# A change to a kernel

A Trainium2 kernel in raw Bass. Each change is traced through the code before it is run; then its result is given, and at the end why.

## The inputs

From the reference program:

~~~python
kernel_name = 'mk_xattn_seq_d1_seqx_r4_ac4c1b'
_drawn_inputs = setup_inputs
def setup_inputs(seed: int=0):
    np.random.seed(seed)
    _w = jnp.asarray
    def _rec_inputs():
        import jax
        import jax.numpy as jnp
        _rk = jax.random.key(seed)
        x = -0.0002928 + 1 * jax.random.normal(jax.random.fold_in(_rk, 1), (8, 256, 256), jnp.float32)
        _lenS = 256 - jax.random.randint(jax.random.fold_in(_rk, 7), (8,), 0, max(1, 256 // 4) + 1, jnp.int32)
        _lenS2 = 256 - jax.random.randint(jax.random.fold_in(_rk, 8), (8,), 0, max(1, 256 // 4) + 1, jnp.int32)
        _ctx_768P = jax.random.normal(jax.random.fold_in(_rk, 11), (8, 16, 192), jnp.float32)
        _ctx_768c = jax.random.dirichlet(jax.random.fold_in(_rk, 511), 0.3 * jnp.ones((16,), jnp.float32), (8, 256))
        _ctx_768t = jnp.einsum('bsk,bkd->bsd', _ctx_768c, _ctx_768P)
        _ctx_768t = _ctx_768t * jax.lax.rsqrt(jnp.mean(jnp.square(_ctx_768t)) + 1e-12) * 0.953939
        ctx_768 = 2.09791e-05 + 1.00001 * (_ctx_768t + 0.3 * jax.random.normal(jax.random.fold_in(_rk, 611), (8, 256, 192), jnp.float32))
        return (x, ctx_768)
    x, ctx_768 = _rec_inputs()
    def _L0_xattn_setup():
        import jax, jax.numpy as jnp
        import numpy as np
        D_Q, D_CTX, N_HEADS, HEAD_DIM = (256, 192, 16, 64)
        INNER = N_HEADS * HEAD_DIM
        EPS = 1e-05
        def _layernorm(x, gamma, beta):
            mu = jnp.mean(x, axis=-1, keepdims=True)
            var = jnp.var(x, axis=-1, keepdims=True)
            return (x - mu) * jax.lax.rsqrt(var + EPS) * gamma + beta
        key = jax.random.key(seed)
        ks = jax.random.split(key, 8)
        B, NQ, NC = (4, 256, 256)
        s_q = 1.0 / np.sqrt(D_Q)
        s_c = 1.0 / np.sqrt(D_CTX)
        s_i = 1.0 / np.sqrt(INNER)
        return {'x': jax.random.normal(ks[0], (B, NQ, D_Q), jnp.float32), 'context': jax.random.normal(ks[1], (B, NC, D_CTX), jnp.float32), 'Wq': jax.random.normal(ks[2], (D_Q, INNER), jnp.float32) * s_q, 'Wk': jax.random.normal(ks[3], (D_CTX, INNER), jnp.float32) * s_c, 'Wv': jax.random.normal(ks[4], (D_CTX, INNER), jnp.float32) * s_c, 'Wo': jax.random.normal(ks[5], (INNER, D_Q), jnp.float32) * s_i, 'bo': jnp.zeros((D_Q,), jnp.float32), 'gamma': jnp.ones((D_Q,), jnp.float32), 'beta': jnp.zeros((D_Q,), jnp.float32)}
    _L0_xattn_all = _L0_xattn_setup()
    _L0_xattn_in = {k: v for k, v in _L0_xattn_all.items() if k in ('Wq', 'Wk', 'Wv', 'Wo', 'bo', 'gamma', 'beta')}
    del _L0_xattn_all
    return {'x': x, 'ctx_768': ctx_768, 'L0_xattn_Wq': _L0_xattn_in['Wq'], 'L0_xattn_Wk': _L0_xattn_in['Wk'], 'L0_xattn_Wv': _L0_xattn_in['Wv'], 'L0_xattn_Wo': _L0_xattn_in['Wo'], 'L0_xattn_bo': _L0_xattn_in['bo'], 'L0_xattn_gamma': _L0_xattn_in['gamma'], 'L0_xattn_beta': _L0_xattn_in['beta']}
def setup_inputs(seed=0):
    import zlib
    import numpy as np
    out = dict(_drawn_inputs(seed))
    spreads = {'L0_xattn_bo': (0.0, 0.1), 'L0_xattn_gamma': (1.0, 0.2), 'L0_xattn_beta': (0.0, 0.309)}
    factors = {}
    for name, (base, spread) in spreads.items():
        noise = np.random.default_rng([zlib.crc32(name.encode()), seed]).standard_normal(out[name].shape)
        drawn = base * np.exp(spread * noise) if base else spread * noise
        out[name] = jnp.asarray(drawn.astype(out[name].dtype))
    for name, factor in factors.items():
        out[name] = (out[name] * factor).astype(out[name].dtype)
    return out
~~~

## The kernel

This version passes the check below. Parts that the changes do not touch are left out, as marked.

~~~python
import concourse.bass as bass
from concourse import mybir
from contextlib import ExitStack
def cross_attention_block(nc, x, ctx_in, w_q, w_k, w_v, w_o, b_o, gamma, beta, out):
    fp32 = mybir.dt.float32
    fp32r = mybir.dt.float32r
    ALU = mybir.AluOpType
    ACT = mybir.ActivationFunctionType
    AX = mybir.AxisListType.X
    P = 128
    SEQS, ROWS, D = x.shape
    D_CTX = ctx_in.shape[2]
    INNER = w_q.shape[1]
    HEAD = 64
    HALF = P // 2
    PAIRS = INNER // P
    RT = ROWS // P
    DT = D // P
    EPS = 1e-5
    SCALE = HEAD ** -0.5
    GROUP = 4
    BATCH = 2
    HEADS = 2 * BATCH
    PER_SEQ = PAIRS // BATCH
    STEPS = SEQS * PER_SEQ
    LOOP_FROM, LOOP_STEPS, LOOPS = 2, 2 * PER_SEQ, 3
    LAST = STEPS + 2
    CT = 3
    CREST = D_CTX - P
    x_v = x.rearrange("b (r p) d -> b p r d", p=P)
    c_v = ctx_in.rearrange("b (r p) d -> b p r d", p=P)
# ... lines 32 to 52 stand in the diff
            return ctx.enter_context(nc.sbuf_tensor(name, shape, dt))
        def bank(name):
            return ctx.enter_context(nc.psum_tensor(name, [P, 512], fp32))
        def sem(name):
            return ctx.enter_context(nc.semaphore(name))
        w_raw = sb("w_raw", [P, TILES, INNER])
        w_hi = sb("w_hi", [P, TILES, INNER], fp32r)
        w_lo = sb("w_lo", [P, TILES, INNER], fp32r)
        ident = sb("ident", [P, P])
        gamma_c = sb("gamma_c", [P, DT])
        beta_c = sb("beta_c", [P, DT])
        bo_b = sb("bo_b", [P, D])
        neg_half = sb("neg_half", [P, RT])
        x_in = sb("x_in", [P, 2, RT, D])
        c_in = sb("c_in", [P, 2, RT, D_CTX])
        bn = sb("bn", [P, RT, 6])
        mean_var = sb("mean_var", [P, RT, 2])
        var_eps = sb("var_eps", [P, RT])
        rstd = sb("rstd", [P, RT])
        x_norm = sb("x_norm", [P, RT, D])
        x_bias = sb("x_bias", [P, 2, RT, D])
        h_full = sb("h_full", [P, DT, ROWS])
        h_hi = sb("h_hi", [P, 2, DT, ROWS], fp32r)
        h_lo = sb("h_lo", [P, 2, DT, ROWS], fp32r)
        c_t = sb("c_t", [P, 2, CT, ROWS], fp32r)
        qk_hi = sb("qk_hi", [P, BATCH, 2, ROWS], fp32r)
        qk_lo = sb("qk_lo", [P, BATCH, 2, ROWS], fp32r)
        v_sb = sb("v_sb", [P, 2, RT, GROUP * P])
        neg_max = sb("neg_max", [P, HEADS, RT])
        sums = sb("sums", [P, HEADS, RT])
        inv = sb("inv", [P, HEADS, RT])
        prob = sb("prob", [P, HEADS, RT, ROWS])
        prob_t = sb("prob_t", [P, HEADS, RT, ROWS])
        mix_hi = sb("mix_hi", [P, BATCH, ROWS], fp32r)
        mix_lo = sb("mix_lo", [P, BATCH, ROWS], fp32r)
        y_sb = sb("y_sb", [P, 2, RT, D])
        st_ps = [bank(f"st{e}_ps") for e in range(HEADS)]
        mix_ps = bank("mix_ps")
        o_ps = bank("o_ps")
        w0_ps = bank("w0_ps")
        w1_ps = bank("w1_ps")
        w_in = [sem(f"w_in{i}") for i in range(len(PIECES))]
        x_loaded = [sem("x_loaded0"), sem("x_loaded1")]
        c_loaded = [sem("c_loaded0"), sem("c_loaded1")]
        small_in = sem("small_in")
        bo_in = sem("bo_in")
        ident_zero = sem("ident_zero")
        consts_ready = sem("consts_ready")
        w_hi_ready = sem("w_hi_ready")
        w_lo_ready = sem("w_lo_ready")
        w_lo_pool_ready = sem("w_lo_pool_ready")
        stats_done = sem("stats_done")
        aggr_done = sem("aggr_done")
        var_ready = sem("var_ready")
        rstd_ready = sem("rstd_ready")
        x_norm_ready = sem("x_norm_ready")
        x_bias_ready = sem("x_bias_ready")
# ... lines 110 to 115 stand in the diff
        c_lo_ready = sem("c_lo_ready")
        projected = sem("projected")
        qk_hi_ready = sem("qk_hi_ready")
        qk_lo_ready = sem("qk_lo_ready")
        v_made = sem("v_made")
        v_ready = sem("v_ready")
        scores_made = sem("scores_made")
        max_ready = sem("max_ready")
        prob_ready = sem("prob_ready")
        inv_ready = sem("inv_ready")
        scaled = sem("scaled")
        turned = sem("turned")
        prob_t_ready = [sem("prob_t_ready_even"), sem("prob_t_ready_odd")]
        mixed = sem("mixed")
        mix_hi_ready = sem("mix_hi_ready")
        mix_lo_ready = sem("mix_lo_ready")
        o_added = sem("o_added")
        y_ready = sem("y_ready")
        y_free = [sem("y_free0"), sem("y_free1")]
        block = ctx.enter_context(nc.Block())
        def of_seq(u, offset, first=0):
            b, rest = divmod(u - offset, PER_SEQ)
            return b if rest == 0 and first <= b < SEQS else None
        def walk(engine, step):
            for u in range(-1, LOOP_FROM):
                step(u, lambda n: 0)
            with engine.Fori(0, LOOPS) as turn:
                for u in range(LOOP_FROM, LOOP_FROM + LOOP_STEPS):
                    step(u, lambda n: turn * n)
            for u in range(LOOP_FROM + LOOP_STEPS * LOOPS, LAST):
                step(u, lambda n: 0)
        def weights_ready(engine, n):
            engine.wait_ge(w_hi_ready, n)
            lo = sum(1 for piece in LO_VECTOR if piece < n)
            if lo:
                engine.wait_ge(w_lo_ready, lo)
# ... lines 152 to 158 stand in the diff
                return n if isinstance(n, int) else sp.snap(n)
            def load_weight(n):
                i, c0, c1 = PIECES[n]
                dst = w_raw[:, i, c0:c1]
                if i in (Q0, Q0 + 1):
                    sp.dma_start(dst, w_q[(i - Q0) * P:(i - Q0 + 1) * P, c0:c1])\
                        .then_inc(w_in[n], 16)
                elif i < O0:
                    w = w_k if i < Q0 else w_v
                    if i in (K0, V0):
                        sp.dma_start(dst, w[0:P, c0:c1]).then_inc(w_in[n], 16)
                    else:
                        for half in range(2):
                            sp.dma_start(w_raw[half * HALF:(half + 1) * HALF, i, c0:c1],
                                         w[P:D_CTX, c0:c1]).then_inc(w_in[n], 16)
                else:
                    first = ((i - O0) * GROUP + c0 // D) * P
# ... lines 176 to 187 left out
            for n in range(10, len(PIECES)):
                load_weight(n)
            def step(u, turns):
                b = of_seq(u, LOAD, 2)
                if b is not None:
# ... lines 193 to 198 left out
                b = of_seq(u, PUT)
                if b is not None:
                    sequence, added = number(b + turns(2)), number(b + 1 + turns(2))
                    sp.wait_ge(y_ready, added)
                    sp.dma_start(y_v[sequence], y_sb[:, b % 2, :, :]).then_inc(y_free[b % 2], 16)
            walk(sp, step)
            for k in range(2):
                sp.wait_ge(y_free[k], 16 * (SEQS // 2 + 1))
        @block.gpsimd
        def _(pool):
            pool.dma_start(gamma_c[:, :], gamma.rearrange("(t p) -> p t", p=P),
                           allow_slow_non_contiguous=True).then_inc(small_in, 16)
            pool.dma_start(beta_c[:, :], beta.rearrange("(t p) -> p t", p=P),
                           allow_slow_non_contiguous=True).then_inc(small_in, 16)
            nc.gpsimd.memset(ident[:, :], 0.0).then_inc(ident_zero, 1)
            nc.gpsimd.memset(neg_half[:, :], -0.5).then_inc(ident_zero, 1)
            pool.wait_ge(ident_zero, 2)
# ... lines 216 to 222 stand in the diff
                nc.gpsimd.tensor_tensor(w_lo[:, i, c0:c1], w_raw[:, i, c0:c1],
                                        w_hi[:, i, c0:c1].bitcast(fp32), ALU.subtract)\
                    .then_inc(w_lo_pool_ready, 1)
            def deviation(b):
                pool.wait_ge(var_ready, b + 1)
                nc.gpsimd.tensor_tensor(rstd[:, :], var_eps[:, :], neg_half[:, :], ALU.pow)\
                    .then_inc(rstd_ready, 1)
            def bias(b):
                for r in range(RT):
                    last = nc.gpsimd.tensor_tensor(x_bias[:, b % 2, r, :], x_in[:, b % 2, r, :],
# ... lines 233 to 242 stand in the diff
                    deviation(b)
                if 0 <= u < STEPS:
                    for e in range(HEADS):
                        pool.wait_ge(inv_ready, HEADS * u + e + 1)
                        for r in range(RT):
                            last = nc.gpsimd.tensor_scalar(prob[:, e, r, :], prob[:, e, r, :],
                                                           inv[:, e, r:r + 1], SCALE,
                                                           ALU.mult, ALU.mult)
# ... lines 251 to 259 stand in the diff
                                                ALU.subtract).then_inc(h_lo_ready, 1)
                    if b >= 2:
                        pool.wait_ge(y_ready, b - 1)
                    pool.wait_ge(x_norm_ready, b + 1)
                    bias(b)
            for u in range(-1, LAST):
                step(u, lambda n: 0)
        @block.scalar
        def _(act):
            act.dma_start(c_in[:, 0, :, :], c_v[0]).then_inc(c_loaded[0], 16)
            def weight_hi(n):
                i, c0, c1 = PIECES[n]
                act.wait_ge(w_in[n], 32 if i in (K0 + 1, V0 + 1) else 16)
                nc.scalar.activation(w_hi[:, i, c0:c1], w_raw[:, i, c0:c1], ACT.Copy)\
                    .then_inc(w_hi_ready, 1)
            def context_hi(b, ps):
                nc.scalar.activation(c_t[:, b % 2, 0, :], ps[:, 0:ROWS], ACT.Copy)
                nc.scalar.activation(c_t[HALF:P, b % 2, 1, :], ps[HALF:P, ROWS:2 * ROWS], ACT.Copy)\
                    .then_inc(c_hi_ready, 1)
            def hidden(b, ps):
                for d in range(DT):
                    last = nc.scalar.activation(h_full[:, d, :], ps[:, d * ROWS:(d + 1) * ROWS],
# ... lines 282 to 301 stand in the diff
                    context_hi(b, w1_ps)
                b = of_seq(u, SPLIT_H, 1)
                if b is not None:
                    act.wait_ge(h_lo_ready, DT * b + turns(4))
                    act.wait_ge(x_turned, b + 1 + turns(2))
                    hidden(b, w1_ps)
                def probabilities(e):
                    if 0 <= u < STEPS:
                        act.wait_ge(max_ready, HEADS * u + e + 1 + turns(32))
                        for r in range(RT):
                            last = nc.scalar.activation(prob[:, e, r, :],
                                                        st_ps[e][:, r * ROWS:(r + 1) * ROWS],
                                                        ACT.Exp, bias=neg_max[:, e, r:r + 1],
                                                        accum_out=sums[:, e, r:r + 1])
                        last.then_inc(prob_ready, 1)
                def keys_hi(a):
                    t = BATCH * u + BATCH + a
                    if t < BATCH * STEPS:
                        act.wait_ge(projected, t + 1 + turns(16))
# ... lines 321 to 327 stand in the diff
                    nc.scalar.activation(mix_hi[:, :, :].rearrange("p a b -> p (a b)"),
# ... lines 329 to 336 stand in the diff
                    if u >= 1:
                        act.wait_ge(mixed, u + turns(8))
                    for e in range(0, HEADS, 2):
                        act.wait_ge(turned, HEADS * u + e + 1 + turns(32))
# ... lines 341 to 346 stand in the diff
            for k in range(2):
                nc.vector.memset(y_sb[:, k, :, :], 0.0).then_inc(y_free[k], 16)
            def weight_lo(n):
                i, c0, c1 = PIECES[n]
                dve.wait_ge(w_hi_ready, n + 1)
                nc.vector.tensor_tensor(w_lo[:, i, c0:c1], w_raw[:, i, c0:c1],
                                        w_hi[:, i, c0:c1].bitcast(fp32), ALU.subtract)\
                    .then_inc(w_lo_ready, 1)
            def statistics(b, turns):
                k = b % 2
                dve.wait_ge(x_loaded[k], 16 * (b // 2 + 1) + turns(16))
                for r in range(RT):
                    last = nc.vector.bn_stats(bn[:, r, :], x_in[:, k, r, :])
                last.then_inc(stats_done, 1)
                dve.wait_ge(stats_done, b + 1 + turns(2))
                nc.vector.memset(var_eps[:, :], 0.0)
                for r in range(RT):
                    last = nc.vector.bn_aggr(mean_var[:, r, :], bn[:, r, :])
                last.then_inc(aggr_done, 1)
                dve.wait_ge(aggr_done, b + 1 + turns(2))
                nc.vector.tensor_scalar(var_eps[:, :], mean_var[:, :, 1], EPS, None, ALU.add)\
                    .then_inc(var_ready, 1)
            def norm(b, turns):
                dve.wait_ge(rstd_ready, b + 1 + turns(2))
                for r in range(RT):
                    last = nc.vector.tensor_scalar(x_norm[:, r, :], x_in[:, b % 2, r, :],
                                                   mean_var[:, r, 0:1], rstd[:, r:r + 1],
                                                   ALU.subtract, ALU.mult)
                last.then_inc(x_norm_ready, 1)
            def context_lo(b, ps, turns):
                dve.wait_ge(c_hi_ready, b + 1 + turns(2))
                nc.vector.tensor_tensor(c_t[:, b % 2, 2, :], ps[:, 0:ROWS],
                                        c_t[:, b % 2, 0, :].bitcast(fp32), ALU.subtract)
                nc.vector.tensor_tensor(c_t[0:HALF, b % 2, 1, :], ps[HALF:P, ROWS:2 * ROWS],
# ... lines 381 to 397 stand in the diff
                    k = b % 2
                    dve.wait_ge(y_free[k], 16 * (b // 2 + 1) + turns(16))
                    dve.wait_ge(x_bias_ready, b + 1 + turns(2))
                    dve.wait_ge(o_added, PER_SEQ * (b + 1) + turns(8))
                    nc.vector.tensor_tensor(y_sb[:, k, :, :].rearrange("p a b -> p (a b)"),
                                            o_ps[:, :],
                                            x_bias[:, k, :, :].rearrange("p a b -> p (a b)"),
                                            ALU.add).then_inc(y_ready, 1)
                def maximum(e):
                    if 0 <= u < STEPS:
                        dve.wait_ge(scores_made, HEADS * u + e + 1 + turns(32))
                        nc.vector.tensor_reduce(neg_max[:, e, :],
                                                st_ps[e][:, :].rearrange("p (r j) -> p r j", r=RT),
                                                AX, ALU.max, negate=True).then_inc(max_ready, 1)
                def inverse(e):
                    if 0 <= u < STEPS:
                        dve.wait_ge(prob_ready, HEADS * u + e + 1 + turns(32))
                        nc.vector.reciprocal(inv[:, e, :], sums[:, e, :]).then_inc(inv_ready, 1)
                def keys_lo(a):
                    t = BATCH * u + BATCH + a
                    if t < BATCH * STEPS:
                        dve.wait_ge(qk_hi_ready, t + 1 + turns(16))
                        nc.vector.tensor_tensor(qk_lo[:, a, :, :].rearrange("p a b -> p (a b)"),
                                                (w0_ps, w1_ps)[a][:, :],
                                                qk_hi[:, a, :, :].rearrange("p a b -> p (a b)")
                                                .bitcast(fp32), ALU.subtract)\
                            .then_inc(qk_lo_ready, 1)
                maximum(0)
                maximum(1)
                b = of_seq(u, SPLIT_C, 1)
                if b is not None:
                    context_lo(b, w1_ps, turns)
                maximum(2)
# ... lines 431 to 436 stand in the diff
                                            mix_ps[:, :],
                                            mix_hi[:, :, :].rearrange("p a b -> p (a b)")
# ... lines 439 to 450 stand in the diff
                for n in LO_VECTOR_LATE.get(u, ()):
                    weight_lo(n)
                if 0 <= u < STEPS:
                    if u >= 1:
                        dve.wait_ge(mixed, u + turns(8))
                    for e in range(1, HEADS, 2):
                        dve.wait_ge(turned, HEADS * u + e + 1 + turns(32))
                        nc.vector.tensor_copy(prob_t[:, e, :, :].rearrange("p a b -> p (a b)"),
                                              st_ps[e][:, :]).then_inc(prob_t_ready[1], 1)
# ... lines 460 to 469 stand in the diff
            def context_products(first):
                tiles = ((0, 0), (1, 1), (0, 2))
                return [(w_hi, first + i, k) for i, k in tiles] + \
                       [(w_lo, first + i, k) for i, k in tiles[:2]]
            def keep_warm():
                for _ in range(WARM):
                    nc.tensor.transpose(o_ps[:, 0:P], ident[:, :], ident[:, :])
            def turn_c(b, ps):
                for d, first in enumerate((0, D_CTX - P)):
                    for r in range(RT):
                        last = nc.tensor.transpose(
# ... lines 481 to 491 stand in the diff
                for a in range(BATCH):
                    pe.wait_ge(qk_lo_ready, BATCH * u + a + 1 + turns(16))
                    if u >= 1:
                        for h in range(2):
                            pe.wait_ge(prob_t_ready[h], BATCH * (u - 1) + a + 1 + turns(16))
                    passes = ((qk_hi, qk_hi), (qk_hi, qk_lo), (qk_lo, qk_hi))
                    for r in range(RT):
                        for n, (q, key) in enumerate(passes):
                            for h in range(2):
                                own = slice(h * HALF, (h + 1) * HALF)
                                last = nc.tensor.matmul(
                                    st_ps[2 * a + h][:, r * ROWS:(r + 1) * ROWS],
                                    q[own, a, 1, r * P:(r + 1) * P], key[own, a, 0, :],
                                    start=n == 0, stop=n == len(passes) - 1)
                                if r == RT - 1 and n == len(passes) - 1:
                                    last.then_inc(scores_made, 1)
            def mix(w, turns):
                pe.wait_ge(v_ready, RT * (w // RT) + RT + turns(8))
                if w >= 1:
                    pe.wait_ge(mix_lo_ready, w + turns(8))
                for a in range(BATCH):
                    for h in range(2):
                        pe.wait_ge(prob_t_ready[h], BATCH * w + a + 1 + turns(16))
                    p = (BATCH * w + a) % GROUP
                    for j in range(RT):
                        for h in range(2):
                            last = nc.tensor.matmul(
                                mix_ps[h * HALF:(h + 1) * HALF, a * ROWS:(a + 1) * ROWS],
                                v_sb[:, w // RT % 2, j, p * P + h * HALF:p * P + (h + 1) * HALF],
# ... lines 521 to 549 stand in the diff
                    weights_ready(pe, FOR_O[w])
                if s == 0 and b >= 1:
                    pe.wait_ge(y_ready, b + turns(2))
                pe.wait_ge(mix_lo_ready, w + 1 + turns(8))
                for a in range(BATCH):
                    o, cols = divmod(BATCH * s + a, GROUP)
                    cols = slice(cols * D, (cols + 1) * D)
                    for r in range(RT):
                        passes = ((mix_hi, w_hi), (mix_lo, w_hi), (mix_hi, w_lo))
                        for n, (m, wt) in enumerate(passes):
                            last = nc.tensor.matmul(
                                o_ps[:, r * D:(r + 1) * D], m[:, a, r * P:(r + 1) * P],
                                wt[:, O0 + o, cols], start=s == 0 and a == 0 and n == 0 and r == 0,
                                stop=s == PER_SEQ - 1 and a == BATCH - 1 and n == 2,
                                skip_group_check=True)
                last.then_inc(o_added, 1)
            def turn(u, turns):
                for e in range(HEADS):
                    pe.wait_ge(scaled, HEADS * u + e + 1 + turns(32))
                    for r in range(RT):
                        for j in range(RT):
                            last = nc.tensor.transpose(
                                st_ps[e][:, j * ROWS + r * P:j * ROWS + (r + 1) * P],
                                prob[:, e, r, j * P:(j + 1) * P], ident[:, :])
                    last.then_inc(turned, 1)
            def values(n, turns):
                g, j = divmod(n, RT)
# ... lines 577 to 583 stand in the diff
                                            w[:, i, half * PIECE:(half + 1) * PIECE],
                                            start=m == 0, stop=m == len(passes) - 1,
                                            skip_group_check=True)
                last.then_inc(v_made, 1)
            pe.wait_ge(consts_ready, 1)
            keep_warm()
            pe.wait_ge(c_loaded[0], 16)
# ... lines 591 to 598 stand in the diff
                if 1 <= u <= STEPS:
# ... lines 600 to 634 stand in the diff
_OUTS = [((8, 256, 256), "float32")]
def kernel(**inputs):
    import numpy as _np
    import concourse.bacc as _bacc
    from concourse import mybir as _mybir
    from concourse.bass_utils import run_bass_kernel_spmd as _run
    nc = _bacc.Bacc("TRN2", target_bir_lowering=False, num_devices=1)
    arrays, args = {}, []
    for name in _INS:
        a = _np.ascontiguousarray(inputs[name])
        arrays[f"in_{name}_dram"] = a
        args.append(nc.dram_tensor(f"in_{name}_dram", a.shape, _mybir.dt.from_np(a.dtype), kind="ExternalInput").ap())
    for i, (shape, dtype) in enumerate(_OUTS):
        dt = _mybir.dt.from_np(_np.dtype(dtype))
        args.append(nc.dram_tensor(f"out_{i}_dram", shape, dt, kind="ExternalOutput").ap())
    cross_attention_block(nc, *args)
    r = _run(nc, [arrays], core_ids=[0])
    return r.results[0]["out_0_dram"]
~~~

## The check

Each version is built for the chip and then run in the instruction-level simulator with its race detector on. The run must end, and the outputs must be finite and agree with the reference within bounds. A version can fail by a data race, a semaphore race, a deadlock, NaN or inf, wrong values, a read of memory that it has not written, or a refusal by the build. The simulator fills memory that was never written with NaN and refuses most reads of bytes that still belong to an earlier tile.

## Change 1, to the kernel above

~~~diff
--- before.py
+++ after.py
@@ -32,21 +32,21 @@
     y_v = out.rearrange("b (r p) d -> b p r d", p=P)
     K0, Q0, V0, O0, TILES = 0, 2, 4, 6, 8
     QUART, PIECE = INNER // 4, INNER // 2
-    PIECES = [(i, 0, QUART) for i in (K0, K0 + 1, Q0, Q0 + 1)]
+    QK_TILES = (K0, K0 + 1, Q0, Q0 + 1)
+    PIECES = [(i, 0, QUART) for i in QK_TILES] + [(i, QUART, PIECE) for i in QK_TILES]
     PIECES += [(i, 0, PIECE) for i in (V0, V0 + 1)]
-    PIECES += [(i, QUART, PIECE) for i in (K0, K0 + 1, Q0, Q0 + 1)]
+    PIECES += [(i, PIECE, INNER) for i in QK_TILES]
     PIECES += [(O0, 0, PIECE)]
-    PIECES += [(i, PIECE, INNER) for i in (K0, K0 + 1, Q0, Q0 + 1)]
     PIECES += [(i, PIECE, INNER) for i in (V0, V0 + 1)]
     PIECES += [(O0, PIECE, INNER), (O0 + 1, 0, PIECE), (O0 + 1, PIECE, INNER)]
-    FOR_QK = {0: 4, 2: 10, 4: 15}
-    FOR_V = {0: 6, 1: 17}
-    FOR_O = {0: 11, 1: 18, 2: 19, 3: 20}
-    LO_VECTOR = (0, 1, 4, 5, 6, 7, 10, 13, 14, 15, 16)
-    LO_POOL = (2, 3, 8, 9, 11, 12, 17, 18, 19)
-    HI_LATE = {-1: (6, 7, 8, 9), 0: (10, 11, 12, 13, 14), 1: (15, 16, 17, 18, 19)}
-    LO_VECTOR_LATE = {-1: (4, 5, 6, 7), 0: (10, 13, 14), 1: (15, 16)}
-    LO_POOL_LATE = {-1: (8, 9), 0: (11, 12), 1: (17, 18, 19)}
+    FOR_QK = {0: (2, 4), 2: (6, 8), 4: (12, 14)}
+    FOR_V = {0: 10, 1: 17}
+    FOR_O = {0: 15, 1: 18, 2: 19, 3: 20}
+    LO_VECTOR = (0, 4, 5, 8, 9, 10, 11, 14, 15, 16)
+    LO_POOL = (1, 2, 3, 6, 7, 12, 13, 17, 18, 19)
+    HI_LATE = {0: (10, 11), 1: (14, 15, 16)}
+    LO_VECTOR_LATE = {0: (10, 11), 1: (14, 15, 16)}
+    LO_POOL_LATE = {0: (12, 13), 1: (17, 18, 19)}
     WARM = 6
     with ExitStack() as ctx:
         def sb(name, shape, dt=fp32):
@@ -110,6 +110,8 @@
         x_turned = sem("x_turned")
         c_turned = sem("c_turned")
         h_full_ready = sem("h_full_ready")
+        h_hi_first = sem("h_hi_first")
+        h_second = sem("h_second")
         h_hi_ready = sem("h_hi_ready")
         h_lo_ready = sem("h_lo_ready")
         c_hi_ready = sem("c_hi_ready")
@@ -152,7 +154,7 @@
             lo = sum(1 for piece in LO_POOL if piece < n)
             if lo:
                 engine.wait_ge(w_lo_pool_ready, lo)
-        LOAD, STATS, NORM, SPLIT_C, SPLIT_H, PUT = -6, -5, -4, -3, -2, PER_SEQ + 1
+        LOAD, STATS, TURN_C, NORM, SPLIT_C, SPLIT_H, PUT = -6, -4, -4, -3, -3, -2, PER_SEQ + 1
         @block.sync
         def _(sp):
             def number(n):
@@ -216,7 +218,6 @@
             nc.gpsimd.affine_select(out=ident[:, :], in_=ident[:, :], compare_op=ALU.not_equal,
                                     fill=1.0, base=0, pattern=[[-1, P]], channel_multiplier=1)\
                 .then_inc(consts_ready, 1)
-            pool.dma_start(bo_b[:, :], b_o.partition_broadcast(P)).then_inc(bo_in, 16)
             def weight_lo(n):
                 i, c0, c1 = PIECES[n]
                 pool.wait_ge(w_hi_ready, n + 1)
@@ -233,10 +234,9 @@
                                                    bo_b[:, :], ALU.add)
                 last.then_inc(x_bias_ready, 1)
             deviation(0)
-            for n in (2, 3):
+            pool.dma_start(bo_b[:, :], b_o.partition_broadcast(P)).then_inc(bo_in, 16)
+            for n in (1, 2, 3, 6, 7):
                 weight_lo(n)
-            pool.wait_ge(bo_in, 16)
-            bias(0)
             def step(u, turns):
                 b = of_seq(u, NORM, 1)
                 if b is not None:
@@ -251,9 +251,12 @@
                         last.then_inc(scaled, 1)
                 for n in LO_POOL_LATE.get(u, ()):
                     weight_lo(n)
+                if u == 1:
+                    pool.wait_ge(bo_in, 16)
+                    bias(0)
                 b = of_seq(u, SPLIT_H, 1)
                 if b is not None:
-                    pool.wait_ge(h_hi_ready, DT * b + DT)
+                    pool.wait_ge(h_hi_ready, DT * b)
                     for d in range(DT):
                         nc.gpsimd.tensor_tensor(h_lo[:, b % 2, d, :], h_full[:, d, :],
                                                 h_hi[:, b % 2, d, :].bitcast(fp32),
@@ -282,20 +285,28 @@
                                                 ACT.Identity, bias=beta_c[:, d:d + 1],
                                                 scale=gamma_c[:, d:d + 1])
                     last.then_inc(h_full_ready, 1)
+            weight_hi(0)
             act.wait_ge(c_turned, 1)
             context_hi(0, st_ps[0])
-            weight_hi(0)
-            weight_hi(1)
+            for n in (1, 2, 3):
+                weight_hi(n)
             act.wait_ge(small_in, 32)
             act.wait_ge(x_turned, 1)
-            hidden(0, st_ps[1])
-            for n in range(2, 6):
-                weight_hi(n)
+            nc.scalar.activation(h_full[:, 0, :], st_ps[1][:, 0:ROWS], ACT.Identity,
+                                 bias=beta_c[:, 0:1], scale=gamma_c[:, 0:1])\
+                .then_inc(h_full_ready, 1)
+            act.wait_ge(h_full_ready, 1)
+            nc.scalar.activation(h_hi[:, 0, 0, :], h_full[:, 0, :], ACT.Copy)\
+                .then_inc(h_hi_first, 1)
+            weight_hi(4)
+            weight_hi(5)
             def step(u, turns):
-                if 0 <= u < STEPS:
-                    act.wait_ge(v_made, u + 1 + turns(8))
-                    nc.scalar.activation(v_sb[:, u // RT % 2, u % RT, :], w0_ps[:, :], ACT.Copy)\
+                def values_out(n):
+                    act.wait_ge(v_made, n + 1 + turns(8))
+                    nc.scalar.activation(v_sb[:, n // RT % 2, n % RT, :], w0_ps[:, :], ACT.Copy)\
                         .then_inc(v_ready, 1)
+                if 1 <= u < STEPS:
+                    values_out(u)
                 b = of_seq(u, SPLIT_C, 1)
                 if b is not None:
                     act.wait_ge(c_turned, b + 1 + turns(2))
@@ -321,7 +332,11 @@
                         nc.scalar.activation(qk_hi[:, a, :, :].rearrange("p a b -> p (a b)"),
                                              (w0_ps, w1_ps)[a][:, :], ACT.Copy)\
                             .then_inc(qk_hi_ready, 1)
+                if u == 1:
+                    weight_hi(12)
                 probabilities(0)
+                if u == 1:
+                    weight_hi(13)
                 probabilities(1)
                 if 1 <= u <= STEPS:
                     act.wait_ge(mixed, u + turns(8))
@@ -329,8 +344,16 @@
                                          mix_ps[:, :], ACT.Copy).then_inc(mix_hi_ready, 1)
                 probabilities(2)
                 keys_hi(0)
+                if u == -1:
+                    weight_hi(6)
+                    weight_hi(7)
                 probabilities(3)
                 keys_hi(1)
+                if u == -1:
+                    weight_hi(8)
+                    weight_hi(9)
+                if u == 0:
+                    values_out(0)
                 for n in HI_LATE.get(u, ()):
                     weight_hi(n)
                 if 0 <= u < STEPS:
@@ -341,6 +364,9 @@
                         nc.scalar.activation(prob_t[:, e, :, :].rearrange("p a b -> p (a b)"),
                                              st_ps[e][:, :], ACT.Copy)\
                             .then_inc(prob_t_ready[0], 1)
+                if u == 1:
+                    for n in (17, 18, 19):
+                        weight_hi(n)
             walk(act, step)
         @block.vector
         def _(dve):
@@ -381,17 +407,22 @@
                                         c_t[HALF:P, b % 2, 1, :].bitcast(fp32), ALU.subtract)\
                     .then_inc(c_lo_ready, 1)
             statistics(0, lambda n: 0)
+            weight_lo(0)
             norm(0, lambda n: 0)
             context_lo(0, st_ps[0], lambda n: 0)
-            for n in (0, 1):
-                weight_lo(n)
-            for d in range(DT):
-                dve.wait_ge(h_full_ready, d + 1)
-                nc.vector.tensor_copy(h_hi[:, 0, d, :], h_full[:, d, :]).then_inc(h_hi_ready, 1)
-                dve.wait_ge(h_hi_ready, d + 1)
-                nc.vector.tensor_tensor(h_lo[:, 0, d, :], h_full[:, d, :],
-                                        h_hi[:, 0, d, :].bitcast(fp32), ALU.subtract)\
-                    .then_inc(h_lo_ready, 1)
+            dve.wait_ge(small_in, 32)
+            dve.wait_ge(x_turned, 1)
+            nc.vector.tensor_scalar(h_full[:, 1, :], st_ps[2][:, 0:ROWS], gamma_c[:, 1:2],
+                                    beta_c[:, 1:2], ALU.mult, ALU.add).then_inc(h_second, 1)
+            dve.wait_ge(h_second, 1)
+            nc.vector.tensor_copy(h_hi[:, 0, 1, :], h_full[:, 1, :]).then_inc(h_second, 1)
+            dve.wait_ge(h_second, 2)
+            nc.vector.tensor_tensor(h_lo[:, 0, 1, :], h_full[:, 1, :],
+                                    h_hi[:, 0, 1, :].bitcast(fp32), ALU.subtract)
+            dve.wait_ge(h_hi_first, 1)
+            nc.vector.tensor_tensor(h_lo[:, 0, 0, :], h_full[:, 0, :],
+                                    h_hi[:, 0, 0, :].bitcast(fp32), ALU.subtract)\
+                .then_inc(h_lo_ready, DT)
             def step(u, turns):
                 b = of_seq(u, PUT)
                 if b is not None:
@@ -431,6 +462,13 @@
                 inverse(0)
                 maximum(3)
                 inverse(1)
+                if u == 0:
+                    weight_lo(8)
+                    weight_lo(9)
+                b = of_seq(u, NORM, 1)
+                if b is not None:
+                    dve.wait_ge(x_turned, b + turns(2))
+                    norm(b, turns)
                 if 1 <= u <= STEPS:
                     dve.wait_ge(mix_hi_ready, u + turns(8))
                     nc.vector.tensor_tensor(mix_lo[:, :, :].rearrange("p a b -> p (a b)"),
@@ -439,12 +477,16 @@
                                             .bitcast(fp32), ALU.subtract)\
                         .then_inc(mix_lo_ready, 1)
                 inverse(2)
+                if u == -1:
+                    weight_lo(4)
                 keys_lo(0)
+                if u == -1:
+                    weight_lo(5)
                 inverse(3)
                 b = of_seq(u, SPLIT_H, 1)
                 if b is not None:
                     for d in range(DT):
-                        dve.wait_ge(h_full_ready, DT * b + d + 1 + turns(4))
+                        dve.wait_ge(h_full_ready, DT * b + d + turns(4))
                         nc.vector.tensor_copy(h_hi[:, b % 2, d, :], h_full[:, d, :])\
                             .then_inc(h_hi_ready, 1)
                 keys_lo(1)
@@ -460,10 +502,6 @@
                 b = of_seq(u, STATS, 1)
                 if b is not None:
                     statistics(b, turns)
-                b = of_seq(u, NORM, 1)
-                if b is not None:
-                    dve.wait_ge(x_turned, b + turns(2))
-                    norm(b, turns)
             walk(dve, step)
         @block.tensor
         def _(pe):
@@ -481,11 +519,11 @@
                             ps[:, d * ROWS + r * P:d * ROWS + (r + 1) * P],
                             c_in[:, b % 2, r, first:first + P], ident[:, :])
                 last.then_inc(c_turned, 1)
-            def turn_x(ps):
+            def turn_x(banks, apart):
                 for d in range(DT):
                     for r in range(RT):
                         last = nc.tensor.transpose(
-                            ps[:, d * ROWS + r * P:d * ROWS + (r + 1) * P],
+                            banks[d][:, d * apart + r * P:d * apart + (r + 1) * P],
                             x_norm[:, r, d * P:(d + 1) * P], ident[:, :])
                 last.then_inc(x_turned, 1)
             def scores(u, turns):
@@ -521,29 +559,33 @@
                                 prob_t[:, 2 * a + h, j, :], start=j == 0, stop=j == RT - 1,
                                 skip_group_check=True)
                 last.then_inc(mixed, 1)
-            def project(t, a, turns):
+            def project(t, a, turns, keys=True, queries=True):
                 b, p = divmod(t, PAIRS)
                 ps = (w0_ps, w1_ps)[a]
                 cols = slice(p * P, (p + 1) * P)
-                if t in FOR_QK:
-                    weights_ready(pe, FOR_QK[t])
-                if p == 0:
-                    pe.wait_ge(c_lo_ready, b + 1 + turns(2))
-                passes = context_products(K0)
-                for n, (w, i, k) in enumerate(passes):
-                    nc.tensor.matmul(ps[:, 0:ROWS], w[:, i, cols], c_t[:, b % 2, k, :],
-                                     start=n == 0, stop=n == len(passes) - 1,
-                                     skip_group_check=True)
-                passes = [(w_hi, d, h_hi) for d in range(DT)] + [(w_lo, d, h_hi) for d in range(DT)]
-                passes += [(w_hi, d, h_lo) for d in range(DT)]
-                if p == 0:
-                    pe.wait_ge(h_lo_ready, DT * b + DT + turns(4))
-                for n, (w, d, h) in enumerate(passes):
-                    last = nc.tensor.matmul(ps[:, ROWS:2 * ROWS], w[:, Q0 + d, cols],
-                                            h[:, b % 2, d, :],
-                                            start=n == 0, stop=n == len(passes) - 1,
-                                            skip_group_check=True)
-                last.then_inc(projected, 1)
+                if keys:
+                    if t in FOR_QK:
+                        weights_ready(pe, FOR_QK[t][0])
+                    if p == 0:
+                        pe.wait_ge(c_lo_ready, b + 1 + turns(2))
+                    passes = context_products(K0)
+                    for n, (w, i, k) in enumerate(passes):
+                        nc.tensor.matmul(ps[:, 0:ROWS], w[:, i, cols], c_t[:, b % 2, k, :],
+                                         start=n == 0, stop=n == len(passes) - 1,
+                                         skip_group_check=True)
+                if queries:
+                    if t in FOR_QK:
+                        weights_ready(pe, FOR_QK[t][1])
+                    if p == 0:
+                        pe.wait_ge(h_lo_ready, DT * b + DT + turns(4))
+                    passes = [(w, d, h) for w, h in ((w_hi, h_hi), (w_lo, h_hi), (w_hi, h_lo))
+                              for d in range(DT)]
+                    for n, (w, d, h) in enumerate(passes):
+                        last = nc.tensor.matmul(ps[:, ROWS:2 * ROWS], w[:, Q0 + d, cols],
+                                                h[:, b % 2, d, :],
+                                                start=n == 0, stop=n == len(passes) - 1,
+                                                skip_group_check=True)
+                    last.then_inc(projected, 1)
             def output(w, turns):
                 b, s = divmod(w, PER_SEQ)
                 if w in FOR_O:
@@ -577,7 +619,10 @@
                 b, half = divmod(g, 2)
                 if j == 0 and g in FOR_V:
                     weights_ready(pe, FOR_V[g])
-                pe.wait_ge(qk_lo_ready, BATCH * n + 1 + turns(16))
+                if n == 1:
+                    pe.wait_ge(v_ready, 1)
+                else:
+                    pe.wait_ge(qk_lo_ready, BATCH * max(n, 1) + 1 + turns(16))
                 passes = context_products(V0)
                 for m, (w, i, k) in enumerate(passes):
                     last = nc.tensor.matmul(w0_ps[:, :], c_t[:, b % 2, k, j * P:(j + 1) * P],
@@ -591,8 +636,12 @@
             turn_c(0, st_ps[0])
             keep_warm()
             pe.wait_ge(x_norm_ready, 1)
-            turn_x(st_ps[1])
+            turn_x((st_ps[1], st_ps[2]), 0)
+            for a in range(BATCH):
+                project(a, a, lambda n: 0, queries=False)
             keep_warm()
+            for a in range(BATCH):
+                project(a, a, lambda n: 0, keys=False)
             def step(u, turns):
                 if 0 <= u < STEPS:
                     scores(u, turns)
@@ -600,35 +649,41 @@
                     mix(u - 1, turns)
                 for a in range(BATCH):
                     t = BATCH * u + BATCH + a
-                    if t < BATCH * STEPS:
-                        if a == 0 and u >= 0:
+                    if 0 <= u and t < BATCH * STEPS:
+                        if a == 0 and u >= 1:
                             pe.wait_ge(v_ready, u + 1 + turns(8))
+                        if t == BATCH:
+                            pe.wait_ge(qk_lo_ready, 1)
                         if a == 1:
                             b = of_seq(u, SPLIT_C, 1)
                             if b is not None:
                                 pe.wait_ge(c_lo_ready, b + 1 + turns(2))
                             b = of_seq(u, SPLIT_H, 1)
                             if b is not None:
-                                pe.wait_ge(h_full_ready, DT * b + DT + turns(4))
-                            if t >= BATCH:
-                                pe.wait_ge(qk_lo_ready, t - 1 + turns(16))
+                                pe.wait_ge(h_full_ready, DT * b + 1 + turns(4))
+                            pe.wait_ge(qk_lo_ready, t - 1 + turns(16))
                         project(t, a, turns)
                 if 1 <= u <= STEPS:
                     output(u - 1, turns)
-                if 0 <= u < STEPS:
+                if 1 <= u < STEPS:
                     turn(u, turns)
-                if u + 1 < STEPS:
+                if u == 0:
+                    values(0, turns)
+                elif 1 <= u < STEPS - 1:
                     values(u + 1, turns)
-                b = of_seq(u, NORM, 1)
+                b = of_seq(u, TURN_C, 1)
                 if b is not None:
                     pe.wait_ge(c_loaded[b % 2], 16 * (b // 2 + 1) + turns(16))
                     pe.wait_ge(qk_lo_ready, BATCH * u + HEADS + turns(16))
                     turn_c(b, w1_ps)
-                b = of_seq(u, SPLIT_C, 1)
+                if u == 0:
+                    values(1, turns)
+                    turn(0, turns)
+                b = of_seq(u, NORM, 1)
                 if b is not None:
                     pe.wait_ge(x_norm_ready, b + 1 + turns(2))
                     pe.wait_ge(qk_lo_ready, BATCH * u + HEADS + turns(16))
-                    turn_x(w1_ps)
+                    turn_x((w1_ps, w1_ps), ROWS)
             walk(pe, step)
 _INS = ["x", "ctx_768", "L0_xattn_Wq", "L0_xattn_Wk", "L0_xattn_Wv", "L0_xattn_Wo", "L0_xattn_bo",
         "L0_xattn_gamma", "L0_xattn_beta"]
~~~

### Trace

1. Hunks in order.
 - PIECES reordered (20 entries); FOR_QK becomes pairs; LO/HI tables re-split.
 - New semaphores h_hi_first and h_second.
 - STATS moves to -4, NORM to -3; TURN_C = -4 is new.
 - Pool: the bo_b DMA moves later, prologue lows are 1, 2, 3, 6, 7, bias(0) moves to u == 1, and the h_hi_ready wait becomes DT*b.
 - Scalar: prologue order, half 0 of h_full and h_hi, values_out, weight_hi placement.
 - Vector: half 1 of h_full, h_hi and h_lo; norm moves inside the step; h_full_ready thresholds change.
 - Tensor: turn_x on st_ps[1] and st_ps[2]; project split; values(0), values(1) and turn(0) reordered.

2. Constants: PAIRS 8, PER_SEQ 4, STEPS 32, RT = DT = 2, QUART 256, PIECE 512. PIECES: 0-3 are K,K,Q,Q columns 0:256; 4-7 the same tiles 256:512; 8-9 V 0:512; 10-13 K,K,Q,Q 512:1024; 14 O0 first half; 15-16 V second half; 17 O0 second half; 18-19 O1. Twenty in all.

3. Does w_hi_ready count name the right piece? Scalar order: 0; 1,2,3; 4,5; at u=-1 6,7 then 8,9; at u=0 10,11; at u=1 12, 13, then 14,15,16, then 17,18,19. It is monotone. Vector lows: 0; 4,5; 8,9; 10,11; 14,15,16, matching LO_VECTOR. Pool: 1,2,3,6,7; 12,13; 17,18,19, matching LO_POOL. The prefix counts in `weights_ready` therefore mean what they say.

4. Coverage. t=0,1 need columns 0:256: thresholds (2,4). t=2,3 need 256:512: (6,8). t≥4 needs 512:1024: (12,14). V: 10 and 17. Output w=0 reads O0 columns 0:512, threshold 15; w=1, 2, 3 use 18, 19, 20. Each threshold passes the last piece needed.

5. Is the split hidden state for sequence 0 ordered? PE puts d=0 in st_ps[1] and d=1 in st_ps[2], columns 0:256 (`apart` 0). Scalar reads bank 1 and Vector bank 2, both after x_turned 1, so two engines never share a bank. Scalar waits h_full_ready 1 before `h_hi[:, 0, 0, :]`, then increments h_hi_first. Vector waits on h_second 1 and 2 between its own steps, then h_hi_first, then increments h_lo_ready by DT. PE waits h_lo_ready 2, which covers all four halves. The two-pointer-scalar `tensor_scalar` uses fp32 for both, as the Trainium skill asks of two [P,1] scalars in one instruction.

6. Later counts. h_full_ready receives 1 for b=0, then 2 per sequence: after half d of b it is 2b+d. Vector waits `DT * b + d`; PE waits 2b+1. For b=1 these are 2, 3 and 3. h_hi_ready receives nothing for b=0, so it ends sequence b at 2b, Pool's threshold. h_lo_ready still stands at 2b before sequence b, so hidden(1) waits for 2. In the loop two sequences add 4, matching turns(4).

7. PE prologue: key products go to columns 0:256 of w0_ps and w1_ps, query products later to 256:512 of the same banks. Does the later start flag hurt the keys? The Trainium skill's PSUM page says it clears bits over the bank and not data; the key groups are already complete, so their sums stand. `projected` rises once per t, to 2, and the u=-1 step projects nothing. keys_hi at u=-1 waits 1 and 2.

8. u=0 on PE: scores(0) waits qk_lo_ready 1, 2; those follow all prologue reads of st_ps[0..2]. t=2 writes w0_ps after qk_lo_ready 1, t=3 w1_ps after 2. values(0) waits qk_lo_ready 3, so w0 is read out. turn_c(1) waits 4, so w1 is free. values(1) waits v_ready 1. turn(0) waits scaled.
 Can Scalar stall? Its order is probabilities 0-2 with keys_hi(0), probabilities(3), keys_hi(1), values_out(0), 10, 11, prob_t. v_made 1 needs weights 10, with lows 8, 9 on Vector after inverse(1); inverse(1) needs only probabilities(1). Vector's weight_lo(10) waits for Scalar's 11th high, which follows values_out(0). No cycle.

9. Pool at the end of u=0 waits w_hi_ready 13 and 14, which Scalar gives in u=1 around probabilities(0). Could that close a ring? probabilities(0) of u=1 needs scores(1), which needs prob_t of u=0, which needs scaled of u=0; Pool increments scaled before the late lows. values_out(1) needs v_made 2 and context_hi(1) needs c_turned 2, both from PE's u=0. PE's t=4 waits on highs and lows after scores(1) and mix(0). It unwinds.

10. u=1: Vector's norm(1) waits rstd_ready 2. Pool's deviation(1) runs at the start of its u=1, with var_ready 2 from statistics(1) at the end of Vector's u=0. mix_lo comes after norm, and output(0) after mix_lo. Scalar reaches 14 after projected 6, which PE gives before output(0). values(2) needs 17 highs, given before Scalar's prob_t wait. Highs 17-19 come after prob_t; Pool's lows wait there with scaled of u=1 already given. output(1) at u=2 then gets 18.

11. w1_ps in the shifted schedule: turn_c(1) at u=0; context_hi and context_lo at u=1; PE's a=1 waits c_lo_ready 2; t=5; turn_x waits qk_lo_ready 6; hidden(1) at u=2; PE's a=1 waits h_full_ready 3. For b=2 the same at u=4, 5, 6. x_norm is rewritten only after x_turned b, and statistics(b+1) at 4b follows norm(b) at 4b-3 on Vector and waits on stats_done before it rewrites mean_var and var_eps, so both hold. For u=26 and later, b=8 is rejected; the last sequence, 7, falls in the third turn.

12. Values tail: u=1..30 gives n=2..31, with 0 and 1 at u=0. values_out runs 0, then 1..31. project at u=30 waits v_ready 31, present. w0 alternates between projection and values with v_ready and qk_lo_ready on each handover.

13. bias(0) at u=1 waits bo_in 16 itself and precedes bias(1) at u=2, so x_bias_ready keeps its order. Load of sequence 2 into x_in slot 0 starts at u=2 on the sync queue; its waits are left out, and nothing printed shows x_bias_ready missing there. The order that loads pieces 0-9 is also left out.

14. The riskiest new access is the h_hi/h_lo build split over two engines, closed by `dve.wait_ge(h_hi_first, 1)` before the increment by DT. No ring, unordered access or miscount was found; the remaining doubt is the unprinted load waits and the moved bias(0). The forecast is that the version passes.

Verdict before the run: it passes the check (chance of passing: 84 in 100).

### Result

The version passed the check. It also gave the right result on a Trainium2 chip.

## Why change 1 passed

A near version failed with a data race:

~~~text
RaceCondition: Single-core race (core 0)
READ(w_hi) without proper synchronization with prior op WRITE(w_hi) which is Activation instruction #191, but this READ is only synchronized with Activation instructions through #184.
Prior Instruction I-780 : ACT Activation wait:S[w_in17]>=16 out=[dt.float32r@w_hi_set+6656:[[8192, 128], [1, 512]]] in=[dt.float32@w_raw_set+6656:[[8192, 128], [1, 512]], 0, 1, 0] func=ActivationFunctionType.Copy  update:S[w_hi_ready]++1
[cut]
~~~

From that version to this one:

~~~diff
--- before.py
+++ after.py
@@ -45,7 +45,7 @@
     LO_VECTOR = (0, 4, 5, 8, 9, 10, 11, 14, 15, 16)
     LO_POOL = (1, 2, 3, 6, 7, 12, 13, 17, 18, 19)
-    HI_LATE = {0: (10, 11), 1: (14, 15, 16), 2: (17,), 3: (18, 19)}
+    HI_LATE = {0: (10, 11), 1: (14, 15, 16)}
     LO_VECTOR_LATE = {0: (10, 11), 1: (14, 15, 16)}
-    LO_POOL_LATE = {0: (12, 13), 2: (17,), 3: (18, 19)}
+    LO_POOL_LATE = {0: (12, 13), 1: (17, 18, 19)}
     WARM = 6
     with ExitStack() as ctx:
@@ -365,4 +365,7 @@
                                              st_ps[e][:, :], ACT.Copy)\
                             .then_inc(prob_t_ready[0], 1)
+                if u == 1:
+                    for n in (17, 18, 19):
+                        weight_hi(n)
             walk(act, step)
         @block.vector
~~~

`walk` unrolls u = -1, 0, 1 and then emits u = 2 to 9 once inside `engine.Fori(0, LOOPS)`, so any instruction placed at u = 2 to 9 there runs three times. A weight split must run once, because `weights_ready` waits on fixed counts. The passing version places pieces 17, 18 and 19 under `if u == 1:`, before the loop.

The near version had `2: (17,), 3: (18, 19)` in HI_LATE, inside Scalar's loop. The message names the write: it waits on `w_in17`, and offset 6656 = 6*1024 + 512 is `O0`, columns 512 on, which is piece 17. The reader is likely the PE product in `output`.

On the second trip, u = 10, PE waits again for 18 highs, already met by the first trip, while Scalar rewrites piece 17. Counting Scalar's activations plus its first DMA puts the second trip's `mix_hi` at #184 and the rewrite at #191, the message's numbers: there PE's newest order after Scalar comes through `mix_hi` and `mix_lo`. The near version's first trip was ordered by the 18.

Pool walks every u in plain Python, so its `LO_POOL_LATE` entries at 2 and 3 would run once; that their move alone is harmless is not run. The rule comes from the code, and the message confirms it.

The trace in hindsight. The forecast was right. Steps 3 and 10 carry it: the counts name the right pieces, and "Highs 17-19 come after prob_t" at u = 1. Neither asks whether a split could sit in the repeated u = 2 to 9, which is the risk the near run exposed.

Step 11 is false where it says "the last sequence, 7, falls in the third turn". The third turn covers u = 18 to 25; sequence 7 has its `SPLIT_H` work at u = 26, after the loop. The conclusion survives.

Step 13 leaves the x_in load waits and the order of pieces 0 to 9 open, resting on left-out lines; the pass settles both for this run.

To carry over. When one-time work such as a weight split is moved between steps of a software schedule, check whether its step lies inside a hardware loop on that engine, where it would run again under fixed-count waits already met.
